# A change to a kernel

A Trainium2 kernel in raw Bass. Each change is traced through the code before it is run; then its result is given, and at the end why.

## The kernel

This version passes the check below. Parts that the changes do not touch are left out, as marked.

~~~python
from contextlib import ExitStack
import concourse.bass as bass
from concourse import mybir
F32 = mybir.dt.float32
F32R = mybir.dt.float32r
I32 = mybir.dt.int32
ALU = mybir.AluOpType
ACT = mybir.ActivationFunctionType
AX = mybir.AxisListType
P = 128
IMAGES, SIDE, C = 16, 16, 192
SEQ = SIDE * SIDE
# ... lines 13 to 15 left out
CB = C - P
HEADS, HD = 12, 16
QW = C + 3 * HD
KC, VC = C, C + 2 * HD
EXPERTS, HID = 8, 384
TILES = TOKENS // P
QT = 4
QUADS = TILES // QT
HT, HR = 2, 4
LAG = 3
LAG_OUT = LAG + 1
RING = 2
# ... lines 28 to 32 left out
TILES_USED = 2 * TOKENS // P + EXPERTS - 1
TILES_MAX = -(-TILES_USED // XR) * XR
GC = C + CB
ROW = GC + 8
EARLY = (QUADS - 2) * QT
EPS = 1e-5
SCALE = HD ** -0.5
def quad(i, s):
    return RING * i + s
def turned(i, r):
    return i + r // RING, r % RING
def made(n):
    return n + 1 + RING
def freed(n):
    return n + 1
# ... lines 48 to 52 left out
def program(nc, x, xT, w1, w2, lowpass, wqkv, cos, sin, gate, wgu, down, tri, ident, iotas, ytab, out):
# ... lines 54 to 56 left out
    with ExitStack() as whole:
        def keep(name, shape, dt=F32):
            return whole.enter_context(nc.sbuf_tensor(name, shape, dt))
        wa_hi = keep("wa_hi", [P, EXPERTS, 2 * HID], F32R)
        wa_lo = keep("wa_lo", [P, EXPERTS, 2 * HID], F32R)
        wb_hi = keep("wb_hi", [P, EXPERTS, 2 * HID], F32R)
        wb_lo = keep("wb_lo", [P, EXPERTS, 2 * HID], F32R)
        wd = keep("wd", [P, EXPERTS, 3, 2, C], F32R)
# ... lines 65 to 68 left out
        xs = keep("xs", [P, TILES, C])
        shift, rstd = keep("shift", [P, TILES]), keep("rstd", [P, TILES])
        lg = keep("lg", [P, TILES, EXPERTS])
        wqa, wqb = keep("wqa", [P, QW]), keep("wqb", [CB + 1, QW])
        gate_w = keep("gate_w", [P, 6 * EXPERTS])
# ... lines 74 to 76 left out
        later = [(wqa[:], wqkv[0:P, :]), (wqb[:], wqkv[P:C + 1, :]), (gate_w[:], gate)] + tables
        down_in = whole.enter_context(nc.semaphore("down_in"))
        conv_phase(nc, xs, shift, rstd, x_tiles, xT, w1, w2, lowpass, wgu, wa_hi, wa_lo, wb_hi, wb_lo, ytab, eye, ident,
                   later, down, wd, down_in)
        scattered = [whole.enter_context(nc.semaphore(f"scattered{s}")) for s in range(SR)]
        with ExitStack() as middle:
            choice = [middle.enter_context(nc.sbuf_tensor(n, [P, TILES, EXPERTS], F32)) for n in ("pr", "m1", "m2", "both", "gates", "desc")]
            attention_phase(nc, xs, shift, rstd, eye, wqa, wqb, cos_t, sin_t, gate_w, rows, row_tiles, wd, down_in, lg, choice, iotas[1], out, wa_hi)
            routing_phase(nc, lg, choice, tri, iotas, row_tiles, idx_map, tile_exp, switch, out, scattered)
        expert_phase(nc, eye, rows, out, wa_hi, wa_lo, wb_hi, wb_lo, wd, idx_map, tile_exp, switch, scattered)
# ... lines 87 to 93 left out
    def sem(self, name):
        return self.stack.enter_context(self.nc.semaphore(f"{self.phase}_{name}"))
def conv_phase(nc, xs, shift, rstd, x_tiles, xT, w1, w2, lowpass, wgu, wa_hi, wa_lo, wb_hi, wb_lo, ytab, eye, ident,
               later, down, wd, down_in):
    with ExitStack() as stack:
        a = Scope(nc, stack, "conv")
        w1a, w1b = a.sb("w1a", [P, P]), a.sb("w1b", [CB + 1, P])
        w2s = a.sb("w2s", [P, C])
        lp = a.sb("lp", [P, 2, SEQ])
        y_bias = a.sb("y_bias", [P, 1])
        xta, xtb = a.sb("xta", [P, RING, QT * P]), a.sb("xtb", [CB + 1, RING, QT * P])
# ... lines 105 to 109 left out
        w2_hi, w2_lo = a.sb("w2_hi", [P, C], F32R), a.sb("w2_lo", [P, C], F32R)
        stage = a.sb("stage", [P, RING, 2, 2 * HID])
# ... lines 112 to 119 left out
        stage_in = [a.sem(f"stage_in{s}") for s in range(RING)]
# ... lines 121 to 123 left out
        gelu_done, abs_done, hi_done = a.sem("gelu_done"), a.sem("abs_done"), a.sem("hi_done")
# ... lines 125 to 128 left out
        const_hi_done, const_lo_done, lob_done = (a.sem(n) for n in ("const_hi_done", "const_lo_done", "lob_done"))
        g_lo_done, yt_lo_done = a.sem("g_lo_done"), a.sem("yt_lo_done")
        g_made, w2_filled, wide = a.sem("g_made"), a.sem("w2_filled"), a.sem("wide")
        pool_turn, dve_turn = a.sem("pool_turn"), a.sem("dve_turn")
        with nc.Block() as block:
            @block.sync
            def _(sp):
                sp.wait_ge(wide, 2)
                sp.dma_start(w1a[:, 0:DH], w1[0:P, :]).then_inc(w1_in, 16)
                sp.dma_start(w1b[:, 0:DH], w1[P:C + 1, :]).then_inc(w1_in, 16)
                def load(i, s):
                    q = quad(i, s)
                    sp.wait_ge(w1_done, freed(q))
                    sp.dma_start(xta[:, s, :], xT[0:P, bass.ts(q, QT * P)]).then_inc(xt_in[s], 16)
                    sp.dma_start(xtb[0:CB, s, :], xT[P:C, bass.ts(q, QT * P)]).then_inc(xt_in[s], 16)
                def load_rows(i, s):
                    at = bass.ts(quad(i, s), QT)
                    sp.dma_start(xs[:, at, :], x_tiles[:, at, :]).then_inc(x_in[s], 16)
                def load_weights(i, s):
                    q = quad(i, s)
# ... lines 149 to 156 stand in the diff
                sp.wait_ge(w2_filled, 1)
                sp.dma_start(w2s[0:DH + 1, :], w2).then_inc(consts_in, 16)
                sp.dma_start(w2s[DP:DP + DH + 1, :], w2).then_inc(consts_in, 16)
                sp.dma_start(y_bias[:], ytab).then_inc(consts_in, 16)
                sp.dma_start(eye[:], ident).then_inc(consts_in, 16)
                load_rows(0, 0)
                load_rows(0, 1)
                load_weights(0, 0)
                with sp.Fori(1, QUADS // RING) as i:
                    for s in range(RING):
                        load(i, s)
                        load_rows(i, s)
                        load_weights(*turned(i, s - 1))
                load_weights(QUADS // RING - 1, 1)
                for dst, src in later:
                    sp.dma_start(dst, src).then_inc(later_in, 16)
                for e in range(EXPERTS):
                    sp.dma_start(wd[:, e, :, 1, :].bitcast(F32),
                                 down[e].rearrange("(k p) c -> p k c", p=P)).then_inc(down_in, 16)
                sp.wait_ge(later_in, 16 * len(later))
            @block.tensor
            def _(pe):
# ... lines 179 to 183 left out
                def in_product(i, s):
                    q = quad(i, s)
                    pe.wait_ge(xt_in[s], 32 * i + 32)
                    pe.wait_ge(gelu_done, freed(q))
                    for t in range(QT):
                        at = ps_w1[:, s, t * P:(t + 1) * P]
                        nc.tensor.matmul(at, xta[:, s, bass.ts(t, P)], w1a[:], start=True, stop=False)
                        last = nc.tensor.matmul(at, xtb[:, s, bass.ts(t, P)], w1b[:], start=False, stop=True)
                    last.then_inc(w1_done, 1)
                def lowpass_product(i, s):
                    q = quad(i, s)
                    pe.wait_ge(g_lo_done, made(q))
                    pe.wait_ge(abs_done, freed(q))
# ... lines 197 to 202 left out
                def out_product(i, s):
                    q = quad(i, s)
                    pe.wait_ge(yt_lo_done, made(q))
                    pe.wait_ge(added, freed(q))
                    for m in range(2):
                        for h in range(2):
                            at = ps_c[:, s, m, h * C:(h + 1) * C]
                            both = yt_hl[:, s, m, bass.ts(h, P)]
# ... lines 211 to 217 left out
                with pe.Fori(1, QUADS // RING) as i:
# ... lines 219 to 224 left out
                last = QUADS // RING - 1
# ... lines 226 to 229 left out
            def _(act):
                act.sem_inc(gelu_done, RING)
                act.sem_inc(abs_done, RING)
                act.sem_inc(hi_done, RING)
                act.wait_ge(consts_in, 5 * 16)
                act.wait_ge(filled, 2)
                nc.scalar.activation(lp_hi[:], lp[:], ACT.Copy)
                nc.scalar.activation(w2_hi[:], w2s[:], ACT.Copy).then_inc(const_hi_done, 1)
                def gelu(i, s):
                    q = quad(i, s)
                    act.wait_ge(w1_done, made(q))
                    act.wait_ge(fft_done, freed(q))
                    act.wait_ge(g_lo_done, freed(q))
                    nc.scalar.activation(g[:, s].rearrange("p h m d -> p m h d")[:, :, :, 0:DH],
                                         ps_w1[:, s].rearrange("p (m h d) -> p m h d", m=2, h=2)[:, :, :, 0:DH],
                                         ACT.Gelu).then_inc(g_made, 1)
                    act.wait_ge(g_made, q + 1)
                    nc.scalar.activation(g_hi[:, s], g[:, s], ACT.Copy).then_inc(gelu_done, 1)
                def magnitude(i, s):
                    q = quad(i, s)
                    act.wait_ge(fft_done, made(q))
                    act.wait_ge(w2_done, freed(q))
                    act.wait_ge(yt_lo_done, freed(q))
                    nc.scalar.activation(yt[:, s, :], ps_f[:, s, 0:SEQ], ACT.Abs, bias=y_bias[:, 0:1])
                    for m in range(2):
                        b = slice(DP * m, DP * (m + 1))
# ... lines 256 to 264 stand in the diff
                split(0, 0)
                with act.Fori(1, QUADS // RING) as i:
                    gelu(i, 0)
                    magnitude(i - 1, 1)
                    split(i - 1, 1)
                    gelu(i, 1)
                    magnitude(i, 0)
                    split(i, 0)
                last = QUADS // RING - 1
                magnitude(last, 1)
                split(last, 1)
            @block.gpsimd
            def _(pool):
                pool.sem_inc(lo_done, RING)
                pool.sem_inc(pow_done, RING)
                pool.sem_inc(eps_done, RING)
                pool.sem_inc(mean_done, RING)
                pool.sem_inc(dev_done, RING)
                nc.gpsimd.memset(g[:], 0.0).then_inc(filled, 1)
                nc.gpsimd.memset(half[:], -0.5).then_inc(filled, 1)
                pool.wait_ge(filled, 2)
                def split(i, s):
                    q = quad(i, s)
                    pool.wait_ge(hi_done, made(q))
                    pool.sem_inc(pool_turn, 1)
                    nc.gpsimd.tensor_tensor(wa_lo[:, q, :], stage[:, s, 0], wa_hi[:, q, :].bitcast(F32),
                                            ALU.subtract).then_inc(lo_done, 1)
                def deviation(i, s):
                    row_deviation(nc, pool, quad(i, s), s, mv, vtmp, minus, half, shift, rstd, mv_done, eps_done,
                                  pow_done, mean_done, dev_done, pool_turn)
                split(0, 0)
                with pool.Fori(1, QUADS // RING) as i:
                    split(i - 1, 1)
                    deviation(i - 1, 0)
                    split(i, 0)
                    deviation(i - 1, 1)
                last = QUADS // RING - 1
                split(last, 1)
                deviation(last, 0)
                deviation(last, 1)
            @block.vector
            def _(dve):
                nc.vector.memset(w1a[:], 0.0).then_inc(wide, 1)
                nc.vector.memset(w1b[:], 0.0).then_inc(wide, 1)
                nc.vector.memset(xtb[CB:CB + 1, :, :], 1.0).then_inc(bias_row, 1)
# ... lines 310 to 313 left out
                dve.sem_inc(lob_done, RING)
                dve.sem_inc(stats_done, RING)
                dve.sem_inc(mv_done, RING)
                def finish(i, s):
                    q = quad(i, s)
                    dve.wait_ge(x_in[s], 16 * i + 16)
                    dve.wait_ge(w2_done, made(q))
                    for m in range(2):
                        at = xs[:, bass.ts(2 * q + m, 2), :]
                        ins = nc.vector.tensor_tensor(
                            at, ps_c[:, s, m, 0:2 * C].rearrange("p (h c) -> p h c", h=2), at, ALU.add)
                    ins.then_inc(added, 1)
                    row_statistics(nc, dve, q, s, xs, stats, mv, added, stats_done, mv_done, pow_done, mean_done, dve_turn)
                dve.wait_ge(const_hi_done, 1)
                nc.vector.tensor_tensor(lp_lo[:], lp[:], lp_hi[:].bitcast(F32), ALU.subtract)
                nc.vector.tensor_tensor(w2_lo[:], w2s[:], w2_hi[:].bitcast(F32),
                                        ALU.subtract).then_inc(const_lo_done, 1)
                def g_low(i, s):
                    q = quad(i, s)
                    dve.wait_ge(gelu_done, made(q))
                    dve.wait_ge(fft_done, freed(q))
                    nc.vector.tensor_tensor(g_lo[:, s], g[:, s], g_hi[:, s].bitcast(F32),
                                            ALU.subtract).then_inc(g_lo_done, 1)
                def yt_low(i, s):
                    q = quad(i, s)
                    dve.wait_ge(abs_done, made(q))
                    dve.wait_ge(w2_done, freed(q))
                    for m in range(2):
                        b, o = slice(DP * m, DP * (m + 1)), slice(DP * (1 - m), DP * (2 - m))
                        ins = nc.vector.tensor_tensor(yt_hl[o, s, m, :], yt[b, s], yt_hl[b, s, m, :].bitcast(F32),
                                                      ALU.subtract)
                    ins.then_inc(yt_lo_done, 1)
# ... lines 346 to 353 stand in the diff
                split(0, 0)
                with dve.Fori(1, QUADS // RING) as i:
                    g_low(i, 0)
                    yt_low(i - 1, 1)
                    finish(i - 1, 0)
                    split(i - 1, 1)
                    g_low(i, 1)
                    yt_low(i, 0)
                    finish(i - 1, 1)
                    split(i, 0)
                last = QUADS // RING - 1
                yt_low(last, 1)
                finish(last, 0)
                finish(last, 1)
                split(last, 1)
def row_statistics(nc, dve, q, s, xs, stats, mv, written, stats_done, mv_done, pow_done, mean_done, dve_turn):
    dve.wait_ge(written, made(q))
    dve.sem_inc(dve_turn, 1)
    for t in range(QT):
        ins = nc.vector.bn_stats(stats[:, s, t, :], xs[:, QT * q + t, :])
    ins.then_inc(stats_done, 1)
    dve.wait_ge(stats_done, made(q))
    dve.wait_ge(pow_done, freed(q))
    dve.wait_ge(mean_done, freed(q))
    dve.sem_inc(dve_turn, 1)
    for t in range(QT):
        ins = nc.vector.bn_aggr(mv[:, s, t, :], stats[:, s, t, :])
    ins.then_inc(mv_done, 1)
def row_deviation(nc, pool, q, s, mv, vtmp, minus, half, shift, rstd, mv_done, eps_done, pow_done, mean_done,
# ... lines 383 to 389 left out
    nc.gpsimd.tensor_tensor(rstd[:, bass.ts(q, QT)], vtmp[:, s, :], half[:, 0:1].broadcast_to([P, QT]),
# ... lines 391 to 394 left out
    nc.gpsimd.tensor_tensor(shift[:, bass.ts(q, QT)], minus[:, s, :], rstd[:, bass.ts(q, QT)],
                            ALU.mult).then_inc(dev_done, 1)
def normalise(nc, q, xs, shift, rstd, dst):
    for t in range(QT):
        at = QT * q + t
        ins = nc.vector.tensor_scalar(dst[:, t, :], xs[:, at, :], rstd[:, bass.ds(at, 1)],
                                      shift[:, bass.ds(at, 1)], ALU.mult, ALU.add)
    return ins
def normalise_on_scalar(nc, q, xs, shift, rstd, dst):
    for t in range(QT):
        at = QT * q + t
        ins = nc.scalar.activation(dst[:, t, :], xs[:, at, :], ACT.Identity, bias=shift[:, bass.ds(at, 1)],
                                   scale=rstd[:, bass.ds(at, 1)])
    return ins
def transposes(nc, src, eye, bank_a, bank_b):
    for t in range(QT):
        nc.tensor.transpose(bank_a[:, bass.ts(t, P)], src[:, t, 0:P], eye[:])
        ins = nc.tensor.transpose(bank_b[0:CB, bass.ts(t, P)], src[:, t, P:C], eye[:])
    return ins
def attention_phase(nc, xs, shift, rstd, eye, wqa, wqb, cos_t, sin_t, gate_w, rows, row_tiles, wd, down_in, lg, choice, desc_table, out, wa_hi):
    pr, desc = choice[0], choice[5]
    with ExitStack() as stack:
        a = Scope(nc, stack, "attn")
        xn, xr = a.sb("xn", [P, RING, QT, C]), a.sb("xr", [P, RING, QT, C])
        xa, xb = a.sb("xa", [P, RING, QT * P]), a.sb("xb", [CB + 1, RING, QT * P])
        ra = a.sb("ra", [P, 6 * P])
        qkv = a.sb("qkv", [P, RING, QT, QW])
# ... lines 422 to 424 left out
        score, diff = a.sb("score", [P, RING, QT * HEADS]), a.sb("diff", [P, RING, QT * HEADS])
        ex, den = a.sb("ex", [P, RING, QT * HEADS]), a.sb("den", [P, RING, QT * HEADS])
        rec, wt = a.sb("rec", [P, RING, QT * HEADS]), a.sb("wt", [P, RING, QT * HEADS])
        stats, mv = a.sb("stats", [P, RING, QT, 6]), a.sb("mv", [P, RING, QT, 2])
        vtmp, half = a.sb("vtmp", [P, RING, QT]), a.sb("half", [P, 1])
        minus = a.sb("minus", [P, RING, QT])
        zero = a.sb("zero", [P, ROW])
        ps_a, ps_b = a.ps("ps_a", [P, 512]), a.ps("ps_b", [CB, 512])
        ps_ra, ps_rb = a.ps("ps_ra", [P, 512]), a.ps("ps_rb", [P, 512])
        ps_q = a.ps("ps_q", [P, RING, 2, 512])
        ps_lg = slice(2 * QW, 2 * QW + QT * EXPERTS)
        stored, filled, bias_row = a.sem("stored"), a.sem("filled"), a.sem("bias_row")
        xn_done, tr_done, ev_done = a.sem("xn_done"), a.sem("tr_done"), a.sem("ev_done")
        qkv_done, cp_done, kk_done = a.sem("qkv_done"), a.sem("cp_done"), a.sem("kk_done")
        rope_step = a.sem("rope_step")
        prod_done, score_done, diff_done = a.sem("prod_done"), a.sem("score_done"), a.sem("diff_done")
        ex_done, den_done, rec_done, wt_done = a.sem("ex_done"), a.sem("den_done"), a.sem("rec_done"), a.sem("wt_done")
        pv_done, res_done = a.sem("pv_done"), a.sem("res_done")
        stats_done, mv_done = a.sem("stats_done"), a.sem("mv_done")
# ... lines 444 to 449 stand in the diff
        rows_out = [a.sem(f"rows_out{s}") for s in range(RING)]
        base_out = [a.sem(f"base_out{s}") for s in range(RING)]
        out_tiles = out[0:TOKENS, :].rearrange("(t p) c -> p t c", p=P)
        last = QUADS // RING - 1
        with nc.Block() as block:
            @block.sync
            def _(sp):
                for s in range(RING):
                    sp.sem_inc(rows_out[s], 32)
                sp.dma_start(desc[:], desc_table).then_inc(desc_in, 16)
                sp.wait_ge(filled, 2)
                sp.dma_start(rows[TOKENS:TOKENS + P, :], zero[:]).then_inc(stored, 16)
                def store(i, s):
                    q = quad(i, s)
                    sp.wait_ge(xr_done, made(q))
                    sp.dma_start(row_tiles[:, bass.ts(q, QT), 0:C], xr[:, s]).then_inc(rows_out[s], 16)
                    sp.dma_start(row_tiles[:, bass.ts(q, QT), C:GC], xr[:, s, :, P:C]).then_inc(rows_out[s], 16)
                    sp.wait_ge(res_done, made(q))
                    sp.dma_start(out_tiles[:, bass.ts(q, QT), :], xs[:, bass.ts(q, QT), :]).then_inc(base_out[s], 16)
                with sp.Fori(0, QUADS // RING) as i:
                    for s in range(RING):
                        store(i, s)
                sp.wait_ge(stored, 16)
                for s in range(RING):
                    sp.wait_ge(rows_out[s], 32 * (QUADS // RING + 1))
                    sp.wait_ge(base_out[s], 16 * (QUADS // RING))
            @block.tensor
            def _(pe):
                pe.sem_inc(tr_done, RING)
                pe.sem_inc(rtr_done, RING)
                pe.sem_inc(qkv_done, RING)
                def keep_busy(bank, n):
                    for _ in range(n):
                        nc.tensor.matmul(bank[:, 0:HID], wa_hi[:, 0, 0:P], wa_hi[:, 0, 0:HID], start=True, stop=True)
                def turn(i, s):
                    q = quad(i, s)
                    pe.wait_ge(xn_done, made(q))
                    pe.wait_ge(ev_done, q + RING)
                    transposes(nc, xn[:, s], eye, ps_a, ps_b).then_inc(tr_done, 1)
# ... lines 489 to 526 stand in the diff
            def _(act):
                act.sem_inc(ev_done, RING)
                act.sem_inc(xr_done, RING)
                act.sem_inc(rev_done, RING)
                act.sem_inc(cp_done, RING)
                act.sem_inc(ex_done, RING)
                def out_of_psum(i, s):
                    q = quad(i, s)
                    act.wait_ge(tr_done, made(q))
                    act.wait_ge(qkv_done, freed(q))
                    nc.scalar.activation(xa[:, s, :], ps_a[:], ACT.Copy)
                    nc.scalar.activation(xb[0:CB, s, :], ps_b[:], ACT.Copy).then_inc(ev_done, 1)
                def route_out_of_psum(i, s):
                    q = quad(i, s)
# ... lines 541 to 559 stand in the diff
                    nc.scalar.activation(ex[:, s], diff[:, s], ACT.Exp, scale=SCALE).then_inc(ex_done, 1)
                def split(e):
                    nc.scalar.activation(wd[:, e, :, 0, :], wd[:, e, :, 1, :].bitcast(F32), ACT.Copy).then_inc(hi_done, 1)
                def norm_route(i, s):
                    q = quad(i, s)
                    act.wait_ge(rows_out[s], 32 * i + 32)
                    act.wait_ge(rtr_done, freed(q))
                    act.wait_ge(dev_done, made(q))
                    normalise_on_scalar(nc, q, xs, shift, rstd, xr[:, s]).then_inc(xr_done, 1)
                out_of_psum(0, 0)
                act.wait_ge(down_in, 16 * EXPERTS)
# ... lines 571 to 590 stand in the diff
                    pool.sem_inc(c, RING)
                nc.gpsimd.memset(zero[:], 0.0).then_inc(filled, 1)
                nc.gpsimd.memset(half[:], -0.5).then_inc(filled, 1)
                pool.wait_ge(filled, 2)
                nc.gpsimd.memset(xb[CB:CB + 1, :, :], 1.0).then_inc(bias_row, 1)
                pool.wait_ge(bias_row, 1)
                def rotate_key(i, s):
                    q = quad(i, s)
                    pool.wait_ge(cp_done, made(q))
                    pool.wait_ge(prod_done, freed(q))
                    pool.sem_inc(pool_turn, 1)
                    nc.gpsimd.tensor_tensor(ka[:], qkv[:, s, :, KC:KC + 24], cos_t[:], ALU.mult)
                    nc.gpsimd.tensor_tensor(kb[:], qkv[:, s, :, KC + 8:KC + 32], sin_t[:], ALU.mult).then_inc(rope_step, 1)
                    pool.wait_ge(rope_step, 3 * q + 1)
                    nc.gpsimd.tensor_tensor(kr[:], ka[:], kb[:], ALU.add).then_inc(rope_step, 1)
                    pool.wait_ge(rope_step, 3 * q + 2)
                    nc.gpsimd.tensor_tensor(kc[:], kr[:, :, 0:HD], cos_t[:, :, 0:HD], ALU.mult)
                    nc.gpsimd.tensor_tensor(kd[:], kr[:, :, 8:8 + HD], sin_t[:, :, 0:HD], ALU.mult).then_inc(rope_step, 1)
                    pool.wait_ge(rope_step, 3 * q + 3)
                    nc.gpsimd.tensor_tensor(kk[:, s], kc[:], kd[:], ALU.subtract).then_inc(kk_done, 1)
                def split(e):
                    pool.wait_ge(hi_done, e + 1)
                    pool.sem_inc(pool_turn, 1)
                    low = wd[:, e, :, 1, :]
                    nc.gpsimd.tensor_tensor(low, low.bitcast(F32), wd[:, e, :, 0, :].bitcast(F32), ALU.subtract)
                def weigh_value(i, s):
                    q = quad(i, s)
                    pool.wait_ge(wt_done, made(q))
                    pool.sem_inc(pool_turn, 1)
                    w = wt[:, s].rearrange("p (t h) -> p t h", t=QT)
                    for h in range(2):
                        t = slice(2 * h, 2 * h + 2)
                        ins = nc.gpsimd.tensor_tensor(qkv[:, s, t, 0:C].rearrange("p t (h d) -> p t h d", h=HEADS),
                                                      bcast(w[:, t, :], 3, HD),
                                                      bcast(qkv[:, s, t, VC:VC + HD], 2, HEADS), ALU.mult)
                    ins.then_inc(pv_done, 1)
                def deviation(i, s):
                    row_deviation(nc, pool, quad(i, s), s, mv, vtmp, minus, half, shift, rstd, mv_done, eps_done,
                                  pow_done, mean_done, dev_done, pool_turn)
                for e in range(EXPERTS - 3):
                    split(e)
                rotate_key(0, 0)
# ... lines 633 to 640 stand in the diff
                deviation(last, 1)
            @block.vector
            def _(dve):
                for c in (xn_done, prod_done, score_done, diff_done, den_done, rec_done, wt_done, res_done,
                          stats_done, mv_done):
                    dve.sem_inc(c, RING)
                def norm(i, s):
                    q = quad(i, s)
                    dve.wait_ge(tr_done, freed(q))
                    normalise(nc, q, xs, shift, rstd, xn[:, s]).then_inc(xn_done, 1)
                def scores(i, s):
                    q = quad(i, s)
                    dve.wait_ge(kk_done, made(q))
                    for h in range(2):
                        t = slice(2 * h, 2 * h + 2)
                        ins = nc.vector.tensor_tensor(
                            prod[:, t], qkv[:, s, t, 0:C].rearrange("p t (h d) -> p t h d", h=HEADS),
                            bcast(kk[:, s, t, :], 2, HEADS), ALU.mult)
                    ins.then_inc(prod_done, 1)
                    dve.wait_ge(prod_done, made(q))
# ... lines 661 to 663 left out
                    nc.vector.tensor_tensor(diff[:, s], score[:, s], score[:, s], ALU.subtract).then_inc(diff_done, 1)
                def weights(i, s):
                    q = quad(i, s)
# ... lines 667 to 671 left out
                    dve.wait_ge(pv_done, freed(q))
                    nc.vector.tensor_tensor(wt[:, s], den[:, s], rec[:, s], ALU.mult).then_inc(wt_done, 1)
                def residual(i, s):
                    q = quad(i, s)
                    dve.wait_ge(pv_done, made(q))
                    at = xs[:, bass.ts(q, QT), :]
                    nc.vector.tensor_tensor(at, at, qkv[:, s, :, 0:C], ALU.add).then_inc(res_done, 1)
                    row_statistics(nc, dve, q, s, xs, stats, mv, res_done, stats_done, mv_done, pow_done, mean_done, dve_turn)
# ... lines 680 to 682 left out
                    norm(1, n)
                    scores(0, n)
                    if n:
                        residual(0, n - 1)
                    weights(0, n)
                with dve.Fori(1, last) as i:
                    for s in range(RING):
                        norm(i + 1, s)
                        scores(i, s)
                        residual(i - 1 + s, 1 - s)
                        weights(i, s)
                for s in range(RING):
                    scores(last, s)
                    residual(last - 1 + s, 1 - s)
                    weights(last, s)
                residual(last, 1)
                steps = [0]
                def then(ins):
                    ins.then_inc(early_chain, 1)
# ... lines 702 to 708 stand in the diff
                work.append(free[:, 2 * n:2 * n + 12 * EARLY].rearrange("p (k t) -> p k t", k=12))
                choose_experts(nc, dve, then, lg, choice, work, slice(0, EARLY), early_less, early_ex, early_chosen, early_gates)
def choose_experts(nc, dve, then, lg, choice, work, at, diff_done, ex_done, chosen, gates_done):
    pr, m1, m2, both, gates, desc = choice
    tmp, tmp2, red = work
    tt2, ts = nc.vector.tensor_tensor, nc.vector.tensor_scalar
    def reduce(dst, src, op):
        then(nc.vector.tensor_reduce(dst, src, AX.X, op))
    def over(ap):
        return bcast(ap, 2, EXPERTS)
    mx, sm, rs, p1, f1, p2, f2, dn, rd, g1, g2 = (red[:, k, :] for k in range(11))
    reduce(mx, lg[:, at], ALU.max)
    tt2(lg[:, at], lg[:, at], over(mx), ALU.subtract).then_inc(diff_done, 1)
    dve.wait_ge(ex_done, 1)
    reduce(sm, pr[:, at], ALU.add)
    then(nc.vector.reciprocal(rs, sm))
    then(tt2(pr[:, at], pr[:, at], over(rs), ALU.mult))
    reduce(p1, pr[:, at], ALU.max)
    then(tt2(tmp[:], pr[:, at], over(p1), ALU.is_equal))
# ... lines 728 to 730 left out
    then(nc.vector.scalar_tensor_tensor(out=tmp[:], in0=m1[:, at], scalar=-2.0, in1=pr[:, at],
# ... lines 732 to 739 left out
    then(ts(dn, dn, 1e-8, None, ALU.add))
# ... lines 741 to 746 left out
def routing_phase(nc, lg, choice, tri, iotas, row_tiles, idx_map, tile_exp, switch, out, scattered):
    E, T = EXPERTS, TILES
    pr, m1, m2, both, gates, desc = choice
    with ExitStack() as stack:
        a = Scope(nc, stack, "route")
        trit = a.sb("trit", [P, P])
        ones, zero = a.sb("ones", [P, P]), a.sb("zero", [P, C])
# ... lines 754 to 759 left out
        base = lg
# ... lines 761 to 780 left out
        with nc.Block() as block:
# ... lines 782 to 799 left out
            def _(act):
                act.wait_ge(diff_done, 1)
                nc.scalar.activation(pr[:, EARLY:T], lg[:, EARLY:T], ACT.Exp).then_inc(ex_done, 1)
                act.wait_ge(consts_in, 16 * len(consts))
                def token_at(i, s):
                    q = HR * i + s
                    act.wait_ge(hot_done, q + 1)
                    for k in range(2):
                        for t in range(HT):
                            ins = nc.scalar.activation(hot_a[:, s, k, t, :], hot_j[:, s, k, t, :], ACT.Copy,
                                                       scale=idp[:, k, bass.ds(HT * q + t, 1)])
                    ins.then_inc(hot_a_done, 1)
# ... lines 812 to 815 left out
            def _(pe):
# ... lines 817 to 823 left out
                for q in range(TILES // HT):
                    s = q % HR
                    pe.wait_ge(hot_a_done, q + 1)
                    for k in range(2):
                        for t in range(HT):
                            ins = nc.tensor.matmul(ps_m[:, 0:TILES_MAX], hot_b[:, s, k, t, :], hot_a[:, s, k, t, :],
                                                   start=(q + k + t == 0), stop=(q + k + t == TILES // HT - 1 + HT))
                    ins.then_inc(map_done, 1)
            @block.vector
            def _(dve):
                count = [0]
                def then(ins):
                    ins.then_inc(chain, 1)
                    count[0] += 1
                    dve.wait_ge(chain, count[0])
                tt2, ts = nc.vector.tensor_tensor, nc.vector.tensor_scalar
                def reduce(dst, src, op):
                    then(nc.vector.tensor_reduce(dst, src, AX.X, op))
                choose_experts(nc, dve, then, lg, choice, [v[:, EARLY:T] for v in (tmp, tmp2)] + [red[:, :, EARLY:T]],
                               slice(EARLY, T), diff_done, ex_done, chosen, gates_done)
# ... lines 844 to 849 left out
                then(ts(ce[:], inc[:, :, T - 1], float(P - 1), None, ALU.add))
                tt2(tot[:], inc[:], tot[:], ALU.subtract)
                then(nc.vector.tensor_copy(cei[:], ce[:]))
                then(ts(cei[:], cei[:], 7, None, ALU.arith_shift_right))
                then(nc.vector.tensor_copy(ce[:], cei[:]))
                then(nc.vector.tensor_tensor_scan(cum[:], ones[:, 0:E], ce[:], 0.0, ALU.mult, ALU.add))
                then(tt2(start[:], cum[:], ce[:], ALU.subtract))
# ... lines 857 to 865 left out
                ts(keyi[:, 0], posi[:], 7, None, ALU.arith_shift_right)
                then(ts(keyi[:, 1], posi[:], P - 1, None, ALU.bitwise_and))
                then(nc.vector.tensor_copy(keyb[:], keyi[:]))
                def hot(i, s):
                    q = HR * i + s
                    dve.wait_ge(map_done, q + 1)
                    keys = keyb[:, :, :, bass.ts(q, HT)]
# ... lines 873 to 880 left out
                ts(tile_exp[:], e_j[:], float(E - 1), None, ALU.min)
                tt2(e_d[:, 1:TILES_MAX], e_j[:, 1:TILES_MAX], e_j[:, 0:TILES_MAX - 1], ALU.not_equal)
                then(nc.vector.memset(e_d[:, 0:1], 0.0))
                ts(switch[:], e_d[:], 16.0, None, ALU.mult)
                dve.wait_ge(map_done, TILES // HT + HR)
                then(nc.vector.tensor_copy(slot_v[:], ps_m[:, 0:TILES_MAX]))
                ts(slot_t[:], slot_v[:], 0.0, no_row[:, 0:1], ALU.is_equal, ALU.mult)
# ... lines 888 to 890 left out
def expert_phase(nc, eye, rows, out, wa_hi, wa_lo, wb_hi, wb_lo, wd, idx_map, tile_exp, switch, scattered):
    with ExitStack() as stack:
# ... lines 893 to 898 left out
        yy, y = a.sb("yy", [P, RING, 2, C]), a.sb("y", [P, YR, C])
# ... lines 900 to 912 left out
        with nc.Block() as block:
            @block.gpsimd
            def _(pool):
                def gather(j):
                    slot = j % XR
                    nc.gpsimd.indirect_dma_start(
                        xt[:, slot, :], None, rows.ap(),
                        bass.IndirectOffsetOnAxis(ap=idx_map[:, j, 0:1], axis=0)).then_inc(gathered[slot], 16)
                def scatter(j):
                    pool.wait_ge(y_done, made(j))
                    pool.wait_ge(clear, j + 1)
                    nc.gpsimd.indirect_dma_start(
                        out, bass.IndirectOffsetOnAxis(ap=idx_map[:, j, 1:2], axis=0),
# ... lines 926 to 935 left out
            def _(pe):
                for c in (xt_done, gate_done, up_done, ht_done, y_mm):
                    pe.sem_inc(c, RING)
                def expert(i, r):
                    return pe.value_load(tile_exp[0:1, bass.ds(XR * i + r, 1)]) % EXPERTS
# ... lines 941 to 945 left out
                def product(r, e, dst, col, done):
                    s = r % RING
                    at = dst[:, s, 0:HID]
                    w = bass.ds(col, HID)
# ... lines 950 to 953 left out
                    nc.tensor.matmul(at, hb, wb_hi[:, e, w], start=False, stop=False)
                    nc.tensor.matmul(at, hb, wb_lo[:, e, w], start=False, stop=True).then_inc(done, 1)
                def turn_h(i, r):
# ... lines 957 to 959 left out
                    for k in range(3):
                        ins = nc.tensor.transpose(ps_h[:, bass.ts(k, P)], hid[:, s, bass.ts(k, P)], eye[:])
                    ins.then_inc(ht_done, 1)
                def down_product(r, e):
                    s = r % RING
                    both, first = ps_y[:, s, 0:2 * C], ps_y[:, s, 0:C]
                    for k in range(3):
                        hi, lo = h_hi[:, s, bass.ts(k, P)], h_lo[:, s, bass.ts(k, P)]
                        halves = wd[:, bass.ds(e, 1), k].rearrange("p e h c -> p (e h c)")
                        high = wd[:, bass.ds(e, 1), k, 0].rearrange("p e c -> p (e c)")
                        if k == 2:
                            nc.tensor.matmul(first, lo, high, start=False, stop=False)
                        ins = nc.tensor.matmul(both, hi, halves, start=(k == 0), stop=(k == 2))
                        if k < 2:
                            nc.tensor.matmul(first, lo, high, start=False, stop=False)
                    ins.then_inc(y_mm, 1)
# ... lines 976 to 994 left out
                def keep_busy(n):
                    for _ in range(n):
                        nc.tensor.matmul(ps_g[:, 0, 0:HID], wa_hi[:, 0, 0:P], wa_hi[:, 0, 0:HID], start=True, stop=True)
                keep_busy(11)
                turn_x(0, 0)
                keep_busy(4)
# ... lines 1001 to 1016 left out
            def _(act):
                for c in (x_hi_done, silu_done, h_hi_done, weighed):
                    act.sem_inc(c, RING)
                def x_high(i, r):
                    j, s = XR * i + r, r % RING
                    act.wait_ge(xt_done, made(j))
                    nc.scalar.activation(x_hi[:, s, :], ps_x[:, 0:2 * P], ACT.Copy).then_inc(x_hi_done, 1)
# ... lines 1024 to 1027 left out
                def h_high(i, r):
                    j, s = XR * i + r, r % RING
                    act.wait_ge(ht_done, made(j))
                    nc.scalar.activation(h_hi[:, s, :], ps_h[:, 0:HID], ACT.Copy).then_inc(h_hi_done, 1)
                def weigh(i, r):
                    j, slot, s = XR * i + r, r % XR, r % RING
                    e = act.value_load(tile_exp[0:1, bass.ds(j, 1)]) % EXPERTS
                    act.wait_ge(y_mm, made(j))
                    nc.scalar.activation(yy[:, s].rearrange("p h c -> p (h c)"), ps_y[:, s, 0:2 * C], ACT.Copy,
                                         scale=xt[:, slot, bass.ds(GC + e, 1)]).then_inc(weighed, 1)
# ... lines 1038 to 1065 left out
            def _(dve):
# ... lines 1067 to 1074 left out
                def x_low(i, r):
                    j, s = XR * i + r, r % RING
                    dve.wait_ge(x_hi_done, made(j))
                    nc.vector.tensor_tensor(x_lo[:, s, :], ps_x[:, 0:P], x_hi[:, s, 0:P].bitcast(F32),
                                            ALU.subtract).then_inc(x_lo_done, 1)
                    b = x_hi[CB:P, s, P:2 * P]
                    nc.vector.tensor_tensor(b, ps_x[CB:P, P:2 * P], b.bitcast(F32), ALU.subtract).then_inc(x_lob_done, 1)
# ... lines 1082 to 1086 left out
                def h_low(i, r):
                    j, s = XR * i + r, r % RING
                    dve.wait_ge(h_hi_done, made(j))
                    nc.vector.tensor_tensor(h_lo[:, s, :], ps_h[:, 0:HID], h_hi[:, s, :].bitcast(F32),
                                            ALU.subtract).then_inc(h_lo_done, 1)
# ... lines 1092 to 1140 left out
def kernel(**inputs):
# ... lines 1142 to 1147 left out
    x = get["x"].reshape(TOKENS, C)
# ... lines 1149 to 1160 left out
    iotas = [
        rep(np.arange(P)),
        rep(np.tile(EXPERTS - np.arange(EXPERTS), TILES)),
        rep(np.tile((np.arange(TILES) > 0), EXPERTS)),
# ... lines 1165 to 1174 left out
    gate_w = get["L1_ffn_gate_w"].T
    none, blank = np.zeros((CB, EXPERTS), f), np.zeros((P, EXPERTS), f)
    arrays = {
# ... lines 1178 to 1185 left out
        "gate": np.concatenate([gate_w[0:P], blank,
                                rows(gate_w[P:C], none), rows(none, gate_w[0:CB]),
                                blank, gate_w[CB:C]], 1),
        "wgu": np.ascontiguousarray(np.concatenate([get["L1_ffn_gate_bank"], get["L1_ffn_up_bank"]], 2).transpose(1, 0, 2)),
# ... lines 1190 to 1198 left out
    out = nc.dram_tensor("out_0", (TOKENS + PADS * P, C), mb.dt.float32, kind="ExternalOutput").ap()
# ... lines 1200 to 1203 left out
~~~

## The check

Each version is built for the chip and then run in the instruction-level simulator with its race detector on. The run must end, and the outputs must be finite and agree with the reference within bounds. A version can fail by a data race, a semaphore race, a deadlock, NaN or inf, wrong values, a read of memory that it has not written, or a refusal by the build. The simulator fills memory that was never written with NaN and refuses most reads of bytes that still belong to an earlier tile.

## Change 1, to the kernel above

~~~diff
--- before.py
+++ after.py
@@ -149,8 +149,7 @@
                     sp.wait_ge(lo_done, freed(q))
                     sp.wait_ge(lob_done, freed(q))
                     sp.dma_start(stage[:, s, 0], wgu[0:P, q, :]).then_inc(stage_in[s], 16)
-                    for k in range(2):
-                        sp.dma_start(stage[k * CB:(k + 1) * CB, s, 1], wgu[P:C, q, :]).then_inc(stage_in[s], 16)
+                    sp.dma_start(stage[0:CB, s, 1], wgu[P:C, q, :]).then_inc(stage_in[s], 16)
                 load(0, 0)
                 load(0, 1)
                 sp.dma_start(lp[:], lowpass.rearrange("(h p) s -> p h s", p=P)).then_inc(consts_in, 16)
@@ -256,9 +255,11 @@
                         ins = nc.scalar.activation(yt_hl[b, s, m, :], ps_f[b, s, 0:SEQ], ACT.Abs, bias=y_bias[b, 0:1])
                     ins.then_inc(abs_done, 1)
                 def split(i, s):
-                    act.wait_ge(stage_in[s], 48 * i + 48)
+                    act.wait_ge(stage_in[s], 32 * i + 32)
                     nc.scalar.activation(wa_hi[:, quad(i, s), :], stage[:, s, 0], ACT.Copy)
-                    nc.scalar.activation(wb_hi[:, quad(i, s), :], stage[:, s, 1], ACT.Copy).then_inc(hi_done, 1)
+                    for k in range(2):
+                        ins = nc.scalar.activation(wb_hi[k * CB:(k + 1) * CB, quad(i, s), :], stage[0:CB, s, 1], ACT.Copy)
+                    ins.then_inc(hi_done, 1)
                 gelu(0, 0)
                 gelu(0, 1)
                 magnitude(0, 0)
@@ -346,8 +347,10 @@
                 def split(i, s):
                     q = quad(i, s)
                     dve.wait_ge(hi_done, made(q))
-                    nc.vector.tensor_tensor(wb_lo[:, q, :], stage[:, s, 1], wb_hi[:, q, :].bitcast(F32),
-                                            ALU.subtract).then_inc(lob_done, 1)
+                    for k in range(2):
+                        ins = nc.vector.tensor_tensor(wb_lo[k * CB:(k + 1) * CB, q, :], stage[0:CB, s, 1],
+                                                      wb_hi[0:CB, q, :].bitcast(F32), ALU.subtract)
+                    ins.then_inc(lob_done, 1)
                 g_low(0, 0)
                 g_low(0, 1)
                 yt_low(0, 0)
@@ -444,6 +447,7 @@
         eps_done, pow_done, mean_done = (a.sem(n) for n in ("eps_done", "pow_done", "mean_done"))
         dev_done = a.sem("dev_done")
         hi_done, pool_turn, dve_turn = a.sem("hi_done"), a.sem("pool_turn"), a.sem("dve_turn")
+        lg_mm, lg_out = a.sem("lg_mm"), a.sem("lg_out")
         desc_in, early_chain = a.sem("desc_in"), a.sem("early_chain")
         early_less, early_ex, early_chosen, early_gates = (a.sem(n) for n in ("early_less", "early_ex", "early_chosen", "early_gates"))
         xr_done, rtr_done, rev_done = a.sem("xr_done"), a.sem("rtr_done"), a.sem("rev_done")
@@ -489,38 +493,44 @@
                 def turn_route(i, s):
                     q = quad(i, s)
                     pe.wait_ge(rev_done, q + RING)
-                    keep_busy(ps_ra, 5)
+                    if q + LAG >= QUADS:
+                        keep_busy(ps_ra, 5)
                     pe.wait_ge(xr_done, made(q))
                     flat = xr[:, s].rearrange("p t c -> p (t c)")
                     for k in range(6):
                         bank = ps_ra[:, bass.ts(k, P)] if k < 4 else ps_rb[:, bass.ts(k - 4, P)]
                         ins = nc.tensor.transpose(bank, flat[:, bass.ts(k, P)], eye[:])
                     ins.then_inc(rtr_done, 1)
-                def products(i, s, project=True, route=True):
+                def project(i, s):
                     q = quad(i, s)
                     pe.wait_ge(cp_done, freed(q))
-                    if project:
-                        keep_busy(ps_q[:, s, 0], 5)
-                        pe.wait_ge(ev_done, made(q))
-                        for t in range(QT):
-                            at = ps_q[:, s, t // 2, (t % 2) * QW:(t % 2 + 1) * QW]
-                            nc.tensor.matmul(at, xa[:, s, bass.ts(t, P)], wqa[:], start=True, stop=False)
-                            ins = nc.tensor.matmul(at, xb[:, s, bass.ts(t, P)], wqb[:], start=False, stop=True)
-                    if route:
-                        pe.wait_ge(rev_done, made(q - LAG_OUT))
-                        for h in range(2):
-                            pair = ps_q[:, s, 0, bass.ds(ps_lg.start + 2 * h * EXPERTS, 2 * EXPERTS)]
-                            for k in range(3):
-                                ins = nc.tensor.matmul(pair, ra[:, bass.ts(3 * h + k, P)], gate_w[:, bass.ts(k, 2 * EXPERTS)],
-                                                       start=(k == 0), stop=(k == 2))
+                    keep_busy(ps_q[:, s, 0], 5)
+                    pe.wait_ge(ev_done, made(q))
+                    for t in range(QT):
+                        at = ps_q[:, s, t // 2, (t % 2) * QW:(t % 2 + 1) * QW]
+                        nc.tensor.matmul(at, xa[:, s, bass.ts(t, P)], wqa[:], start=True, stop=False)
+                        ins = nc.tensor.matmul(at, xb[:, s, bass.ts(t, P)], wqb[:], start=False, stop=True)
                     ins.then_inc(qkv_done, 1)
+                def logits(q):
+                    pe.wait_ge(rev_done, made(q))
+                    if q >= RING:
+                        pe.wait_ge(lg_out, q - 1)
+                    for h in range(2):
+                        pair = ps_q[:, 1 - q % RING, 0, bass.ds(ps_lg.start + 2 * h * EXPERTS, 2 * EXPERTS)]
+                        for k in range(3):
+                            ins = nc.tensor.matmul(pair, ra[:, bass.ts(3 * h + k, P)], gate_w[:, bass.ts(k, 2 * EXPERTS)],
+                                                   start=(k == 0), stop=(k == 2))
+                    ins.then_inc(lg_mm, 1)
                 keep_busy(ps_ra, 8)
                 turn(0, 0)
                 pe.wait_ge(bias_row, 1)
                 for n in range(QUADS + LAG_OUT):
-                    products(*turned(0, n), project=n < QUADS, route=n >= LAG_OUT)
+                    if n < QUADS:
+                        project(*turned(0, n))
                     if n + 1 < QUADS:
                         turn(*turned(0, n + 1))
+                    if n >= LAG_OUT:
+                        logits(n - LAG_OUT)
                     if 0 <= n - LAG < QUADS:
                         turn_route(*turned(0, n - LAG))
             @block.scalar
@@ -541,19 +551,20 @@
                     act.wait_ge(rtr_done, made(q))
                     nc.scalar.activation(ra[:, 0:4 * P], ps_ra[:], ACT.Copy)
                     nc.scalar.activation(ra[:, 4 * P:6 * P], ps_rb[:, 0:2 * P], ACT.Copy).then_inc(rev_done, 1)
-                def copy_products(i, s, project=True, route=True):
+                def copy_products(i, s):
                     q = quad(i, s)
                     act.wait_ge(qkv_done, made(q))
-                    if project:
-                        act.wait_ge(prod_done, freed(q))
-                        act.wait_ge(res_done, freed(q))
-                        for h in range(2):
-                            ins = nc.scalar.activation(qkv[:, s, 2 * h:2 * h + 2, :],
-                                                       ps_q[:, s, h, 0:2 * QW].rearrange("p (t c) -> p t c", t=2), ACT.Copy)
-                    if route:
-                        ins = nc.scalar.activation(lg[:, bass.ts(q - LAG_OUT, QT), :],
-                                                   ps_q[:, s, 0, ps_lg].rearrange("p (t e) -> p t e", t=QT), ACT.Copy)
+                    act.wait_ge(prod_done, freed(q))
+                    act.wait_ge(res_done, freed(q))
+                    for h in range(2):
+                        ins = nc.scalar.activation(qkv[:, s, 2 * h:2 * h + 2, :],
+                                                   ps_q[:, s, h, 0:2 * QW].rearrange("p (t c) -> p t c", t=2), ACT.Copy)
                     ins.then_inc(cp_done, 1)
+                def copy_logits(q):
+                    act.wait_ge(lg_mm, q + 1)
+                    nc.scalar.activation(lg[:, bass.ts(q, QT), :],
+                                         ps_q[:, 1 - q % RING, 0, ps_lg].rearrange("p (t e) -> p t e", t=QT),
+                                         ACT.Copy).then_inc(lg_out, 1)
                 def exponential(i, s):
                     q = quad(i, s)
                     act.wait_ge(diff_done, made(q))
@@ -571,20 +582,23 @@
                 for e in range(EXPERTS):
                     split(e)
                 for n in range(QUADS + LAG_OUT):
-                    copy_products(*turned(0, n), project=n < QUADS, route=n >= LAG_OUT)
+                    if n < QUADS:
+                        copy_products(*turned(0, n))
                     if LAG <= n < QUADS:
                         norm_route(*turned(0, n - LAG))
                     if n + 1 < QUADS:
                         out_of_psum(*turned(0, n + 1))
+                    if n >= LAG_OUT:
+                        copy_logits(n - LAG_OUT)
+                    if n == EARLY // QT + LAG_OUT - 1:
+                        act.wait_ge(early_less, 1)
+                        nc.scalar.activation(pr[:, 0:EARLY], lg[:, 0:EARLY], ACT.Exp).then_inc(early_ex, 1)
                     if 0 <= n - LAG < QUADS:
                         route_out_of_psum(*turned(0, n - LAG))
                     if n < QUADS:
                         exponential(*turned(0, n))
                     if QUADS - 1 <= n < QUADS + RING:
                         norm_route(*turned(0, n - RING))
-                    if n == EARLY // QT + LAG_OUT - 1:
-                        act.wait_ge(early_less, 1)
-                        nc.scalar.activation(pr[:, 0:EARLY], lg[:, 0:EARLY], ACT.Exp).then_inc(early_ex, 1)
             @block.gpsimd
             def _(pool):
                 for c in (pow_done, eps_done, mean_done, dev_done, kk_done, pv_done):
@@ -633,8 +647,10 @@
                 for n in range(QUADS):
                     if n + 1 < QUADS:
                         rotate_key(*turned(0, n + 1))
+                    if n == QUADS - 1:
+                        deviation(*turned(0, n - 1))
                     weigh_value(*turned(0, n))
-                    if n:
+                    if 0 < n < QUADS - 1:
                         deviation(*turned(0, n - 1))
                     if n < 3:
                         split(EXPERTS - 3 + n)
@@ -702,7 +718,7 @@
                     steps[0] += 1
                     dve.wait_ge(early_chain, steps[0])
                 dve.wait_ge(desc_in, 16)
-                dve.wait_ge(cp_done, made(EARLY // QT + LAG_OUT - 1))
+                dve.wait_ge(lg_out, EARLY // QT)
                 n = EARLY * EXPERTS
                 free = prod[:].rearrange("p t h d -> p (t h d)")
                 work = [free[:, k * n:k * n + n].rearrange("p (t e) -> p t e", e=EXPERTS) for k in range(2)]
~~~

### Trace

1. The hunks, in order.
- `load_weights`: one 64-partition DMA for `stage[0:CB, s, 1]` instead of two; `stage_in` now gains 32 per turn.
- ACT `split`: waits `32 * i + 32`; two copies from `stage[0:CB]` into both halves of `wb_hi`.
- DVE `split`: two subtracts from partitions 0:64 into both halves of `wb_lo`.
- New semaphores `lg_mm`, `lg_out`.
- PE: `products` becomes `project(i, s)` and `logits(q)`; logits go to slot `1 - q % RING` of `ps_q`, bank 0; `keep_busy(ps_ra, 5)` becomes conditional.
- ACT: `copy_products` loses the route part; `copy_logits(q)` is added after `out_of_psum`; the early exponential moves forward.
- Pool: the deviation of quad 6 moves before `weigh_value` of quad 7.
- DVE: waits `lg_out` at 6 instead of `cp_done`.
Sizes: SEQ 256, C 192, CB 64, QW 240. The default batch constants are in unprinted lines; the routing and `EARLY` arithmetic are followed symbolically with N = QUADS.

2. `stage` counts. Each turn of a slot issues two DMAs of 16, so turn i ends at 32(i+1), matching `32 * i + 32`. The next load into the slot waits `lo_done` and `lob_done` at `freed(q)` = q+1. Both start at 2, so q-1 splits are complete, the last being quad q-2, the previous user. Both of those follow `hi_done`, hence the ACT reads. Two turns of one slot cannot mix their increments.

3. Are partitions 64:128 of `stage[:, s, 1]` still read while unwritten? ACT reads `stage[0:CB, s, 1]`, DVE reads the same rows, and Pool reads only `stage[:, s, 0]`, fully written. No reader is left.

4. Operand rules for the k=1 forms. ACT reads start partition 0 and writes start 64. DVE has two SBUF inputs both at partition 0, the same quadrant, with output at 64; the kernel's `yt_low` also writes the opposite half. `wb_hi[0:CB]` is written by ACT before `hi_done`. Its `.then_inc` is on the later copy, and the Trainium skill's PSUM page gives ScalarE a strict FIFO queue. The values of the halves are equal, as before.

5. Logits slots. In loop trip n, `logits(n - 4)` uses slot `1 - (n-4)%2` = (n+1)%2, while `project(n)` uses n%2. Columns start at 2*240 = 480, and 32 columns end at 512: bank 0 of that slot, inside its 2 KiB. Every trip's logits thus sit in the bank of projections n-1 and n+1.

6. First question: can `logits(n-4)` overwrite the bank while ACT is copying projection n-1? It waits `rev_done` at `made(n-4)` = n-1, base 2, so n-3 evacuations are done, the last for quad n-4. ACT issues `route_out_of_psum(n-4)` in trip n-1, after `copy_products(n-1)`. In a strict FIFO this orders the copy before the write. For n = N the same route holds, although no `project` runs. The line `pe.wait_ge(rev_done, made(q))` closes this one.

7. Second question: can two logits use one slot too early? `logits(q)` waits `lg_out` at q-1, so copies 0..q-2 are finished; q-2 is the former user of that slot. Closed.

8. Third question: is the next projection in the bank ordered after the logits have been copied out? Take n = 4. PE issues `project(4)` in slot 0, `turn(5)`, `logits(0)` in slot 1 bank 0, `turn_route(1)`, then `project(5)` in slot 1. ACT in trip 4 issues `copy_products(4)`, `norm_route(1)`, `out_of_psum(5)`, `copy_logits(0)`, `route_out_of_psum(1)`, `exponential(4)`.
The waits on PE between `logits(0)` and the writes of `project(5)` are:
- `turn_route(1)`: `rev_done` at 1+2 = 3, base 2, so one evacuation, quad 0, from ACT trip 3.
- `turn_route(1)`: `xr_done` at `made(1)` = 4, base 2, so `norm_route(1)`, issued in ACT trip 4 before `copy_logits(0)`.
- `project(5)`: `cp_done` at `freed(5)` = 6, base 2, so copies 0..3, from ACT trip 3 at the latest.
After this, `keep_busy(ps_q[:, s, 0], 5)` writes columns 0:384 of slot 1 bank 0. None of those waits covers `copy_logits(0)`, which reads columns 480:512 of the same bank on all partitions.

9. Does the later wait save at least the real matmuls? `ev_done` at `made(5)` = 8, base 2, means six evacuations, the last being `out_of_psum(5)`. ACT issues it immediately before `copy_logits(0)`, so it does not cover the read. `lg_out` is waited on by PE only in `logits`: `logits(2)` in trip 6 waits for 1, after `project(5)` has already written. Through `lg_mm`, ACT waits for PE, which is the opposite direction.

10. Could different columns make this harmless? The rows and bank are the same. The Trainium skill's PSUM page states that TensorE writing and ScalarE reading one bank and quadrant together collide even at disjoint columns, and asks for ordering by bank. `start=True` also clears written-bits over the whole bank. A middle trip is the same: for trip n the unordered pair is `copy_logits(n-4)` against `project(n+1)`, for each 4 <= n with n+1 < N. Past N there is no projection. In the old code the logits were written under `cp_done` ordering, read by `copy_products` and counted by `cp_done`, so the next user waited for the read. The split removed that link.

11. Is the overlap near in time? After `logits(0)` PE has six transposes and then the filler. ACT starts its copy after `lg_mm`, and it may be delayed by `out_of_psum(5)`. Nothing bounds that delay.

12. `ra` reuse: `route_out_of_psum(n-3)` follows `rtr_done` of `turn_route(n-3)`, issued after `logits(n-4)` on PE, whose matmuls complete in order. The read is over before the overwrite.

13. Moved early exponential: it is in trip `EARLY//QT + 3`, after `copy_logits` number `EARLY//QT - 1`, so `lg_out` has reached DVE's threshold. DVE reaches it after `residual(last)`, needing Pool's last `weigh_value` and `exponential(N-1)`, issued in trip N-1, earlier than trip N+1. Pool's moved `deviation(N-2)` needs `residual(N-2)`, which DVE issues before `weights(N-1)` and which needs only `weigh_value(N-2)`. No cycle appears.

14. Weighing: the conversion of `wb_hi`/`wb_lo`, the logits' own slot reuse, `ra` and the moved waits hold. The pair `copy_logits(n-4)` and `project(n+1)` on one PSUM bank has no ordering path; it is present on every schedule as a missing order. It can be expected to be reported as a PSUM race, first at n = 4, ahead of any wrong value.

Verdict before the run: it fails with a data race (chance of passing: 7 in 100).

### Result

The version failed with a data race.

~~~text
PsumBankConflict: PSUM bank conflict (core 0): PE WRITE(attn_ps_q) and the earlier Activation READ(attn_ps_q) both use PSUM bank 6, partitions 0-31, and nothing orders them: the earlier instruction is Activation instruction #111 and engine PE is only synchronized with Activation instructions through #108.
Prior Instruction I-1424 : ACT Activation wait:S[attn_lg_mm]>=1 out=[dt.float32@lg_set:[[256, 128], [1, 32]]] in=[dt.float32@attn_ps_q_set+1504:[[2048, 128], [1, 32]], 0, 1, 0] func=ActivationFunctionType.Copy  update:S[attn_lg_out]++1
Current Instruction I-1151 :  PE Matmult wait:S[attn_cp_done]>=6 out=[dt.float32@attn_ps_q_set+1024:[[2048, 128], [1, 384]]] in=[dt.float32r@wa_hi_set:[[6144, 128], [1, 384]], dt.float32r@wa_hi_set:[[6144, 128], [1, 128]]] start_tensor_calc=True stop_tensor_calc=True tile_size=(128, 128) tile_position=(0, 0) 
~~~

## Trying a fix

Step 8 found it. The PE line, `attn_cp_done` >= 6, is the filler of `project(5)`, columns 0:384. Activation #111, `attn_lg_mm` >= 1 at offset 1504, is `copy_logits(0)`; PE knows Activation only through #108. The repair must put a `lg_out` wait before that filler.

~~~diff
--- before.py
+++ after.py
@@ -505,4 +505,6 @@
                     q = quad(i, s)
                     pe.wait_ge(cp_done, freed(q))
+                    if q > LAG_OUT:
+                        pe.wait_ge(lg_out, q - LAG_OUT)
                     keep_busy(ps_q[:, s, 0], 5)
                     pe.wait_ge(ev_done, made(q))
~~~

For quad q from 5, `project` waits until `lg_out` is q - 4, so copies 0 to q - 5 are done, the last from the same bank. ACT issues that copy in trip q - 1 and needs only PE work of that trip, so no cycle arises. Later increments follow the wait through `lg_mm`. The remaining risk is a fault hidden behind the first, in left-out lines or the moved exponential. Chance of passing: 90 in 100.

The patched version passed the check.

The pass bears out the cause and shows no second fault in the simulator; the patched version was not run on a chip. The patch cures the fault and keeps the split. It gives up the overlap of `project`'s filler with the logits copy. The forecast's "needs only PE work of that trip" is false: before that copy ACT also waits `prod_done`, `res_done` and `dev_done`, none of which needs `project(q)`. The wait could also stand in `turn_route`. The forecast's "must" is too strong: with `copy_logits` placed before `norm_route` on ACT, the `xr_done` wait of `turn_route` would cover the copy without a new wait.

## Why change 1 failed

The Trainium skill's PSUM page gives the deciding rule: order accesses by bank and quadrant, not by column. By that page, a real overlap on a chip raises `PSUM_COLLISION` and mostly gives the reader wrong data. The code does not exclude an overlap. Before the change, the logits copy sat inside `copy_products`, so `cp_done` counted it. Not run on a chip.

The trace in hindsight. The prediction before the run was right, and by the right cause. Steps 8 and 9 decided it: they listed the PE waits between `logits(0)` and `project(5)` and showed that each stops short of `copy_logits(0)`. The message names the pair and the first place that step 14 gave, and the pass of the patched version fits that step's weighing of the other parts.

One clause of step 13 is false: `residual(N-2)` does not need only `weigh_value(N-2)`. Its `row_statistics` also waits `pow_done` and `mean_done` at `freed(N-2)`, which needs Pool's deviations up to quad N-4, and DVE issues it after `scores(N-1)`, which waits `kk_done`. Pool issues that deviation and `rotate_key(N-1)` before the moved `deviation(N-2)`, so the step's conclusion of no cycle stands.

The first result settles step 10's doubt about disjoint columns, since bank and quadrant suffice for the report. Neither run tests how near in time the accesses come on a chip (step 11). Step 1 is too broad in placing the batch constants in unprinted lines: `IMAGES, SIDE, C = 16, 16, 192` is printed, and only the definition of `TOKENS` is not. Step 13 therefore used symbols; the finding does not rest on that line.

To carry over. When a PSUM read gets its own semaphore instead of sharing one with another read of the bank, check that every later TensorE write to the same bank and quadrants, filler matmuls and other columns included, is ordered after the split-off read. A wait on the new semaphore does this, and so does any other wait, at the write or earlier in TensorE's queue, whose count covers that read.
